# A change to a kernel

A Trainium2 kernel in raw Bass. Each change is traced through the code before it is run; then its result is given, and at the end why.

## The inputs

From the reference program:

~~~python
kernel_name = 'mk_macaron_d1_jaxref_r4_e38fba'
_drawn_inputs = setup_inputs
def setup_inputs(seed: int=0):
    np.random.seed(seed)
    _w = jnp.asarray
    def _L0_attn_setup():
        import jax, jax.numpy as jnp
        import numpy as np
        EMBED_DIM = 256
        NUM_HEADS = 16
        QKV_DIM = EMBED_DIM // NUM_HEADS
        BATCH = 4
        SEQ_LEN = 512
        key = jax.random.key(seed)
        k_x, k_wqkv, k_wout = jax.random.split(key, 3)
        scale_in = 1.0 / np.sqrt(EMBED_DIM)
        X = jax.random.normal(k_x, (BATCH, SEQ_LEN, EMBED_DIM), dtype=jnp.float32)
        W_qkv = jax.random.normal(k_wqkv, (EMBED_DIM, 3 * EMBED_DIM), dtype=jnp.float32) * scale_in
        b_qkv = jnp.zeros((3 * EMBED_DIM,), dtype=jnp.float32)
        W_out = jax.random.normal(k_wout, (EMBED_DIM, EMBED_DIM), dtype=jnp.float32) * scale_in
        b_out = jnp.zeros((EMBED_DIM,), dtype=jnp.float32)
        return {'X': X, 'W_qkv': W_qkv, 'b_qkv': b_qkv, 'W_out': W_out, 'b_out': b_out}
    _L0_attn_in = _L0_attn_setup()
    def _L0_ffn_setup():
        import jax, jax.numpy as jnp
        import numpy as np
        TOP_K = 2
        key = jax.random.key(seed)
        k1, k2, k3, k4 = jax.random.split(key, 4)
        B, T, D, F, E = (2, 256, 256, 512, 8)
        x = jax.random.normal(k1, (B, T, D), dtype=jnp.float32)
        Wg = jax.random.normal(k2, (D, E), dtype=jnp.float32) * 0.02
        W1 = jax.random.normal(k3, (E, D, F), dtype=jnp.float32) * 0.02
        W2 = jax.random.normal(k4, (E, F, D), dtype=jnp.float32) * 0.02
        return {'x': x, 'Wg': Wg, 'W1': W1, 'W2': W2}
    _L0_ffn_in = _L0_ffn_setup()
    _d = {'L0_attn_X': _L0_attn_in['X'], 'L0_attn_W_qkv': _L0_attn_in['W_qkv'], 'L0_attn_b_qkv': _L0_attn_in['b_qkv'], 'L0_attn_W_out': _L0_attn_in['W_out'], 'L0_attn_b_out': _L0_attn_in['b_out'], 'L0_ffn_Wg': _L0_ffn_in['Wg'], 'L0_ffn_W1': _L0_ffn_in['W1'], 'L0_ffn_W2': _L0_ffn_in['W2']}
    _x0 = _d['L0_attn_X']
    _d['L0_attn_X'] = jax.random.normal(jax.random.fold_in(jax.random.key(seed), 1), (8, 512, 256), dtype=_x0.dtype)
    del _x0
    return _d
def setup_inputs(seed=0):
    import zlib
    import numpy as np
    out = dict(_drawn_inputs(seed))
    spreads = {'L0_attn_b_qkv': (0.0, 0.1), 'L0_attn_b_out': (0.0, 0.1)}
    factors = {}
    for name, (base, spread) in spreads.items():
        noise = np.random.default_rng([zlib.crc32(name.encode()), seed]).standard_normal(out[name].shape)
        drawn = base * np.exp(spread * noise) if base else spread * noise
        out[name] = jnp.asarray(drawn.astype(out[name].dtype))
    for name, factor in factors.items():
        out[name] = (out[name] * factor).astype(out[name].dtype)
    return out
~~~

## The kernel

This version passes the check below. Parts that the changes do not touch are left out, as marked.

~~~python
from contextlib import ExitStack
import numpy as np
import concourse.bass as bass
from concourse import mybir
P = 128
F32 = mybir.dt.float32
F32R = mybir.dt.float32r
U32 = mybir.dt.uint32
I32 = mybir.dt.int32
ACT = mybir.ActivationFunctionType
ALU = mybir.AluOpType
AXX = mybir.AxisListType.X
ds = bass.ds
def macaron_kernel(nc, x_in, w_qkv, b_qkv, w_out, b_out, w_gate, w1, w2, out):
    B, S, D = x_in.shape
    E, _, F = w1.shape
    H = 16
    DH = D // H
    TPB = S // P
    T = B * TPB
    DC = D // P
    FC = F // P
    G4 = TPB * E
    REGION = T * P + P
    TILES = -(-(2 * T + E - 1) // 4) * 4
# ... lines 26 to 28 left out
    N = T * P
    META = 4
    DX = D + META
    TOK, E0, W0, W1 = (D + n for n in range(META))
    SPARE = E * REGION
    LOGIT_SCALE = 1.0 / float(np.sqrt(DH))
    assert S == 512 and D == 256 and E == 8 and TPB == 4
    x_tok = x_in.rearrange("b (i p) d -> p (b i) d", p=P)
    out_tok = out.rearrange("(t p) d -> p t d", p=P)
    xs_dram = nc.dram_tensor("xs_lists", [SPARE + P, DX], F32, kind="Internal").ap()
    x1_dram = nc.dram_tensor("x_after_ffn0", [N + P, D], F32, kind="Internal").ap()
    x1_tok = x1_dram.rearrange("(t p) d -> p t d", p=P)
    qk_dram = nc.dram_tensor("qk_parts", [2, 4, P, S], F32, kind="Internal").ap()
    with ExitStack() as ctx:
        def sb(name, shape, dt=F32):
# ... lines 44 to 50 stand in the diff
        qst = sb("qst", [P, 3, PAIRS, S], F32R)
        probs = w2s[:].rearrange("p e c d -> p (e c d)").rearrange("p (r s) -> p r s", s=S)
        vs = sb("vs", [P, 3, TPB, H, VW])
        osb = sb("osb", [P, 2, S])
        attn = sb("attn", [P, 2, TPB, P])
        xT = sb("xT", [P, DC, S])
        wqkv = sb("wqkv", [P, DC, 3, D])
        wout = sb("wout", [P, DC, D])
        wg = sb("wg", [P, DC, E])
        parts = sb("parts", [P, 4 * S + 8 * META], F32R)
        bcol = sb("bcol", [P, 2, 2])
        bv = sb("bv", [P, H, DH])
        bo = sb("bo", [P, D])
# ... lines 64 to 79 left out
        le = attn_flat[:, 0:TILES * E].rearrange("p (j e) -> p j e", e=E)
        lep = osb_flat[:, 0:TILES * E].rearrange("p (j e) -> p j e", e=E)
        rowf, tmpj = (attn_flat[:, TILES * (E + n):TILES * (E + n + 1)] for n in range(2))
        xsT = xT[:].rearrange("p c s -> p (c s)")[:, 0:2 * D].rearrange("p (r d) -> p r d", r=2)
        ysb = attn[:].rearrange("p a q n -> p (a q n)")[:, 0:4 * D].rearrange("p (r d) -> p r d", r=4)
        stats = sb("stats", [P, TPB, 6])
# ... lines 86 to 92 left out
        i8 = sb("i8", [P, TPB, 8], U32)
# ... lines 94 to 103 left out
        slot = sb("slot", [P, TPB, 2], U32)
        e_i = sb("e_i", [P, E], I32)
        e_f = sb("e_f", [P, E])
        e_base = sb("e_base", [P, E])
        j_f = sb("j_f", [P, TILES])
        cnt = sb("cnt", [P, E])
        cnt_i = sb("cnt_i", [P, E], I32)
        nt = sb("nt", [P, E])
        zero8 = sb("zero8", [P, E])
        ends = sb("ends", [P, E])
        start128 = sb("start128", [P, E])
        abase = sb("abase", [P, E])
        dbase = sb("dbase", [P, E])
        pad = sb("pad", [P, E], I32)
        exp_tab = sb("exp_tab", [P, TILES], I32)
        row_tab = sb("row_tab", [P, TILES], I32)
        tok_i = sb("tok_i", [P, T + 1], I32)
# ... lines 121 to 130 stand in the diff
        s_x = sem("x_loaded")
        s_w = sem("ffn_weights_loaded")
        s_wg = sem("gate_weights_loaded")
        s_small = sem("small_weights_loaded")
        s_sorted = sem("qkv_columns_sorted")
        s_iota = sem("iotas_made")
        s_const = sem("constants_made")
        s_dve0 = sem("dve_constants_made")
        class Norm:
            def __init__(self, n):
                self.stats = sem(n + "_stats")
                self.mv = sem(n + "_mean_var")
                self.veps = sem(n + "_var_eps")
                self.rstd = sem(n + "_rstd")
                self.nmr = sem(n + "_neg_mean_rstd")
                self.xn = sem(n + "_rows")
# ... lines 147 to 149 left out
        class Route:
            def __init__(self, n, at):
                self.norm = Norm(n)
                self.lg_at, self.rank_at = at
                self.lg = sem(n + "_logits")
                self.d = sem(n + "_dve_step")
                self.gap = sem(n + "_gap_ready")
                self.exp = sem(n + "_gap_exp")
                self.cum = sem(n + "_counts_ready")
                self.rank = sem(n + "_ranks")
                self.slot = sem(n + "_slots")
                self.sent = sem(n + "_rows_sent")
                self.free = sem(n + "_rows_free")
# ... lines 163 to 168 stand in the diff
            def __init__(self, n):
                self.ld = [sem(f"{n}_rows_loaded{r}") for r in range(4)]
                self.tp = sem(n + "_rows_transposed")
                self.xT = sem(n + "_rowsT_copied")
                self.h = sem(n + "_hidden_made")
                self.relu = sem(n + "_hidden_relu")
                self.hTp = sem(n + "_hidden_transposed")
                self.hT = sem(n + "_hiddenT_copied")
                self.y = sem(n + "_y_made")
                self.idx = sem(n + "_row_tokens")
# ... lines 179 to 185 stand in the diff
        x0, x1 = Expert("x0"), Expert("x1")
        s_spare = sem("spare_tile_written")
        s_x1 = sem("x1_loaded")
        s_res = [sem(f"residual_placed{l}") for l in range(2)]
        s_qk = sem("qk_products")
        s_hi = sem("qk_hi")
        s_lo = sem("qk_lo")
        s_v = sem("v_products")
        s_vs = sem("v_copied")
        s_part = sem("parts_stored")
        s_ld = [sem(f"stack_loaded{c}") for c in range(2)]
        s_bias = sem("out_bias_added")
        s_mm = sem("max_scores")
        s_red = sem("max_reduced")
        s_mtr = sem("max_transposed")
        s_mev = sem("max_negated")
        s_mrow = [sem(f"max_row_placed{c}") for c in range(2)]
        s_sc = sem("scores")
        s_exp = sem("exps")
        s_pv = sem("pv")
        s_oev = sem("heads_copied")
        s_otr = sem("heads_transposed")
        s_rec = sem("sums_inverted")
        s_at = sem("heads_normalised")
        s_ptr = sem("attn_transposed")
        s_pev0 = sem("attnT0_copied")
# ... lines 212 to 225 stand in the diff
            apart(eng)
            for i in range(TPB):
                nc.vector.bn_aggr(mv[:, i, :], stats[:, i, :]).then_inc(n.mv, 1)
            eng.wait_ge(n.mv, TPB * b + TPB)
            nc.vector.tensor_scalar(veps[:], mv[:, :, 1], 1e-5, None, ALU.add).then_inc(n.veps, 1)
        def dve_stats(eng, n, b):
            for i in range(TPB):
                dve_stats_tile(eng, n, b, i)
            dve_aggregate(eng, n, b)
        def dve_rows(eng, n, b, xn, xn_free=None):
            eng.wait_ge(n.rstd, b + 1)
            nc.vector.scalar_tensor_tensor(nmr[:], mv[:, :, 0], -1.0, rstd[:], ALU.mult, ALU.mult
                                           ).then_inc(n.nmr, 1)
            if xn_free is not None:
# ... lines 240 to 246 stand in the diff
            dve_stats(eng, n, b)
            dve_rows(eng, n, b, xn, xn_free)
        def pool_norm(eng, n, b):
            eng.wait_ge(n.veps, b + 1)
            nc.gpsimd.tensor_tensor(rstd[:], veps[:], mhalf[:], ALU.pow).then_inc(n.rstd, 1)
        def pe_norm(eng, n, b, xn, chunks=range(DC), banks=(0, 1)):
            eng.wait_ge(n.xn, TPB * b + TPB)
            for c in chunks:
                for i in range(TPB):
                    mm = nc.tensor.transpose(ps[:, banks[c], i * P:(i + 1) * P], xn[:, i, c * P:(c + 1) * P],
                                             ident[:])
                mm.then_inc(n.tp, 1)
        def act_norm(eng, n, b, bank=0):
            eng.wait_ge(n.tp, 2 * b + 1)
            nc.scalar.copy(xT[:, 0, :], ps[:, bank, :]).then_inc(n.ev0, 1)
        def dve_norm_copy(eng, n, b, bank=1):
            eng.wait_ge(n.tp, 2 * b + 2)
            nc.vector.tensor_copy(xT[:, 1, :], ps[:, bank, :]).then_inc(n.ev1, 1)
        def pe_logits(eng, r, b):
            eng.wait_ge(r.norm.ev0, b + 1)
            eng.wait_ge(r.norm.ev1, b + 1)
# ... lines 268 to 286 left out
        def dve_top2(eng, r, b):
# ... lines 288 to 292 left out
            apart(eng)
# ... lines 294 to 296 left out
            apart(eng)
            for i in range(TPB):
                nc.vector.max_index(i8[:, i, :], m8[:, i, :], lg[:, i, :]).then_inc(r.d, 1)
            nc.vector.tensor_tensor(gap[:], m8[:, :, 1], m8[:, :, 0], ALU.subtract).then_inc(r.gap, 1)
        def dve_onehots(eng, r, b):
# ... lines 302 to 305 left out
            nc.vector.tensor_tensor(
                oh[:], i8f[:].unsqueeze(3).broadcast_to([P, TPB, 2, E]),
                e_f[:].unsqueeze(1).unsqueeze(1).broadcast_to([P, TPB, 2, E]), ALU.is_equal).then_inc(r.d, 1)
            eng.wait_ge(r.d, base + 3 + 2 * TPB)
            nc.vector.tensor_tensor(both[:], oh[:, :, 0, :], oh[:, :, 1, :], ALU.add).then_inc(r.d, 1)
        def dve_counts(eng, r, b):
            base = NSTEP * b
            eng.wait_ge(r.d, base + 4 + 2 * TPB)
            for i in range(TPB):
                nc.vector.tensor_tensor(cum[:, i + 1, :], cum[:, i, :], both[:, i, :], ALU.add).then_inc(r.cum, 1)
                eng.wait_ge(r.cum, TPB * b + i + 1)
        def dve_weights(eng, r, b, xn):
            base = NSTEP * b
            eng.wait_ge(r.exp, b + 1)
            nc.vector.tensor_scalar(gden[:], gexp[:], 2.0, 2.0, ALU.mult, ALU.add).then_inc(r.d, 1)
# ... lines 321 to 323 left out
            apart(eng)
            nc.vector.tensor_copy(xn[:, :, TOK:TOK + 1], tok[:, ds(b * TPB, TPB)].unsqueeze(2)).then_inc(r.slot, 1)
            nc.vector.tensor_copy(xn[:, :, E0:E0 + 1], i8f[:, :, 0:1]).then_inc(r.slot, 1)
            nc.vector.tensor_copy(xn[:, :, W0:W0 + 1], grec[:].unsqueeze(2)).then_inc(r.slot, 1)
            nc.vector.tensor_tensor(xn[:, :, W1:W1 + 1], grec[:].unsqueeze(2), gexp[:].unsqueeze(2), ALU.mult
                                    ).then_inc(r.slot, 1)
        def dve_slots(eng, r, b):
            eng.wait_ge(r.rank, b + 1)
            apart(eng)
            bank, at = r.rank_at
            rkv = ps[:, bank, at:at + G4].rearrange("p (i e) -> p i e", e=E)
            nc.vector.tensor_tensor(rk_base[:], rkv, e_base[:].unsqueeze(1).broadcast_to([P, TPB, E]), ALU.add
# ... lines 336 to 338 left out
            nc.vector.tensor_tensor(pick[:], oh[:], rk_base[:].unsqueeze(2).broadcast_to([P, TPB, 2, E]), ALU.mult
                                    ).then_inc(r.slot, 1)
            eng.wait_ge(r.slot, NSLOT * b + 7)
            if live_b(b, 1):
                if r is r0:
                    eng.wait_ge(r.sent, SENT * b)
                else:
                    eng.wait_ge(r.free, b + 1)
            with nc.allow_low_precision(reason="row numbers below 2**24, exact in float32"):
                nc.vector.tensor_reduce(slot[:], pick[:], AXX, ALU.add).then_inc(r.slot, 1)
        def pool_send(eng, r, b, xn):
            eng.wait_ge(r.slot, NSLOT * b + 8)
            apart(eng)
            for i in range(TPB):
                for k in range(2):
                    nc.gpsimd.indirect_dma_start(
                        out=xs_dram[:, :],
                        out_offset=bass.IndirectOffsetOnAxis(
                            ap=slot[:, i, k:k + 1], axis=0),
                        in_=xn[:, i, :], in_offset=None).then_inc(r.sent, 16)
        SENT = 16 * 2 * TPB
        def pe_total(eng, r):
            eng.wait_ge(r.cum, TPB * B)
            eng.wait_ge(r.slot, NSLOT * B)
            nc.tensor.matmul(ps[:, 2, 0:E], ones[:], cum[:, TPB, :], start=True, stop=True).then_inc(r.total, 1)
        def dve_tables(eng, r):
            n = [0]
            def step(ins):
                ins.then_inc(r.t, 1)
                n[0] += 1
                eng.wait_ge(r.t, n[0])
            eng.wait_ge(r.total, 1)
            step(nc.vector.tensor_copy(cnt[:], ps[:, 2, 0:E]))
            nc.vector.tensor_tensor(pad[:], cnt[:], e_base[:], ALU.add).then_inc(r.pad_ready, 1)
            step(nc.vector.tensor_scalar(cnt_i[:], cnt[:], float(P - 1), None, ALU.add))
            step(nc.vector.tensor_scalar(cnt_i[:], cnt_i[:], 7, None, ALU.arith_shift_right))
            step(nc.vector.tensor_copy(nt[:], cnt_i[:]))
            step(nc.vector.tensor_tensor_scan(ends[:], nt[:], zero8[:], 0.0, ALU.add, ALU.add))
            step(nc.vector.tensor_tensor(start128[:], ends[:], nt[:], ALU.subtract))
            step(nc.vector.tensor_scalar(start128[:], start128[:], float(P), None, ALU.mult))
            step(nc.vector.tensor_tensor(abase[:], e_base[:], start128[:], ALU.subtract))
            step(nc.vector.memset(dbase[:], 0.0))
            step(nc.vector.tensor_tensor(dbase[:, 0:E - 1], abase[:, 1:E], abase[:, 0:E - 1], ALU.subtract))
            step(nc.vector.tensor_tensor(le, ends[:].unsqueeze(1).broadcast_to([P, TILES, E]),
                                         j_f[:].unsqueeze(2).broadcast_to([P, TILES, E]), ALU.is_le))
            step(nc.vector.tensor_reduce(ef[:], le, AXX, ALU.add))
            step(nc.vector.tensor_scalar(exp_tab[:], ef[:], float(E - 1), None, ALU.min))
            step(nc.vector.tensor_tensor(lep, le, dbase[:].unsqueeze(1).broadcast_to([P, TILES, E]), ALU.mult))
            step(nc.vector.tensor_reduce(tmpj, lep, AXX, ALU.add))
            step(nc.vector.scalar_tensor_tensor(rowf, j_f[:], float(P), tmpj, ALU.mult, ALU.add))
            step(nc.vector.tensor_scalar(tmpj, rowf, -1.0, float(SPARE), ALU.mult, ALU.add))
# ... lines 390 to 396 stand in the diff
                row = eng.value_load(pad[0:1, e:e + 1], min_val=0, max_val=E * REGION - P)
                eng.dma_start(xs_dram[ds(row, P), :], pad_rows[:]).then_inc(r.pad, 16)
            eng.wait_ge(r.pad, 16 * E)
            eng.wait_ge(r.sent, SENT * B)
        def expert_engines(q, r):
            STEPS = TILES + 6
            def steps(eng, body):
                for i in range(8):
                    body(i, i % 4)
                with eng.Fori(2, TILES // 4) as it:
                    for u in range(4):
                        body(it * 4 + u, u)
                for i in range(TILES, STEPS):
                    body(i, i % 4)
            def live(i, k):
                return not isinstance(i, int) or 0 <= i - k < TILES
            def ge(eng, s, v):
                if not isinstance(v, int) or v > 0:
                    eng.wait_ge(s, v)
            def turns(i, u, back):
                if isinstance(i, int):
                    return 16 * ((i - back) // 4 + 1)
                return (i - u) * 4 + 16 * ((u - back) // 4 + 1)
            def sp(eng):
                sp_pads(eng, r)
                eng.wait_ge(r.tabs, 1)
                def body(i, u):
                    if live(i, 0):
                        ge(eng, q.tp, i - 3)
                        ge(eng, q.w, i - 3)
                        apart(eng)
                        row = eng.value_load(row_tab[0:1, ds(i, 1)], min_val=0, max_val=SPARE)
                        eng.dma_start(xs[:, u, :], xs_dram[ds(row, P), :]).then_inc(q.ld[u], 16)
                steps(eng, body)
            def pe(eng):
                eng.wait_ge(r.tabs, 1)
                eng.wait_ge(s_w, 32 * E if q is x0 else 48 * E)
                def weights_of(tile):
                    return eng.value_load(exp_tab[0:1, ds(tile, 1)], min_val=0, max_val=E - 1)
                def body(i, u):
# ... lines 437 to 443 left out
                    if live(i, 1):
# ... lines 445 to 448 left out
                        for c in range(DC):
                            mm = nc.tensor.matmul(ps[:, 2 + w, :], xsT[:, w, c * P:(c + 1) * P],
                                                  w1s[:, ds(e, 1), c:c + 1, :].rearrange("p a b f -> p (a b f)"),
# ... lines 452 to 461 left out
                    if live(i, 3):
# ... lines 463 to 465 left out
                        ge(eng, q.ysb, i - 4)
                        for c in range(FC):
                            mm = nc.tensor.matmul(ps[:, 6 + w, 0:D], hidT[:, w, c * P:(c + 1) * P],
                                                  w2s[:, ds(e, 1), c:c + 1, :].rearrange("p a b f -> p (a b f)"),
# ... lines 470 to 472 left out
            def act(eng):
                def body(i, u):
                    if live(i, 0):
                        eng.wait_ge(q.tp, i + 1)
                        ge(eng, q.h, i - 1)
                        nc.scalar.copy(xsT[:, u % 2, :], ps[:, u % 2, 0:D]).then_inc(q.xT, 1)
                    if live(i, 1):
                        w = (u + 1) % 2
                        ge(eng, q.h, i)
                        ge(eng, q.hTp, i - 2)
                        nc.scalar.activation(hid[:, w, :], ps[:, 2 + w, :], ACT.Relu).then_inc(q.relu, 1)
                steps(eng, body)
            def dve(eng):
                def body(i, u):
                    if live(i, 2):
                        w = u % 2
                        ge(eng, q.hTp, i - 1)
                        ge(eng, q.y, i - 3)
                        nc.vector.tensor_copy(hidT[:, w, :], ps[:, 4 + w, :]).then_inc(q.hT, 1)
                    if live(i, 3):
# ... lines 493 to 500 stand in the diff
                        eng.wait_ge(q.ld[u], turns(i, u, 0))
                        apart(eng)
                        nc.vector.tensor_copy(tidx[:, ds(i, 1)], xs[:, u, TOK:TOK + 1]).then_inc(q.idx, 1)
                        nc.vector.tensor_scalar(wsel[:, ds(i, 1)], xs[:, u, E0:E0 + 1], ef[:, ds(i, 1)],
                                                xs[:, u, W0:W0 + 1], ALU.is_equal, ALU.mult).then_inc(q.sel, 1)
                        eng.wait_ge(q.sel, i + 1)
                        nc.vector.tensor_tensor(wrow[:, ds(i, 1)], wsel[:, ds(i, 1)], xs[:, u, W1:W1 + 1], ALU.max
# ... lines 508 to 528 stand in the diff
            eng.wait_ge(s_x1, b * 16 + 16)
            dve_stats(eng, npr, b)
        def dve_early_rows(eng, b):
            def free():
                if live_b(b, 1):
                    eng.wait_ge(s_part, 128 * b)
                if live_b(b, 2):
                    eng.wait_ge(r1.free, b - 1)
            dve_rows(eng, npr, b, xn_p, free)
        def dve_prep(eng, b, bb):
            dve_norm_copy(eng, npr, b)
            if bb is not None:
                dve_normalise(eng, 4 * bb + 3, 1, 1)
            for c in range(2):
                for n in range(2):
                    eng.wait_ge(s_hi, 4 * b + 2 * c + n + 1)
                    nc.vector.scalar_tensor_tensor(
                        part[:, 2 * n + 1, :], ps[:, n, :], bcol[:, c, n:n + 1],
                        part[:, 2 * n, :].bitcast(F32), ALU.add, ALU.subtract).then_inc(s_lo, 1)
                eng.wait_ge(s_v, 2 * b + c + 1)
                nc.vector.tensor_tensor(
                    vs[:, vbuf(b), 2 * c:2 * c + 2, :, 0:DH],
                    ps[:, 2 + c, :].rearrange("p (i h d) -> p i h d", i=2, h=H),
                    bv[:].unsqueeze(1).broadcast_to([P, 2, H, DH]), ALU.add).then_inc(s_vs, 1)
                if c == 0 and bb is not None:
                    dve_attnT(eng, bb)
        def act_prep(eng, b, bb):
            act_norm(eng, npr, b)
            for c in range(2):
                if c == 1 and bb is not None:
                    act_attnT(eng, bb)
                for n in range(2):
                    eng.wait_ge(s_qk, 4 * b + 2 * c + n + 1)
                    if n == 0 and (c or live_b(b, 1)):
# ... lines 563 to 565 left out
        def pe_prep(eng, b, bb):
            if live_b(b, 1):
# ... lines 568 to 574 left out
            for c in range(2):
# ... lines 576 to 584 left out
                if c and live_b(b, 1):
                    eng.wait_ge(s_mev, 2 * b - 1)
                for i in range(2 * c, 2 * c + 2):
                    o = ps[:, 2 + i // 2, (i % 2) * D:(i % 2) * D + D]
# ... lines 589 to 593 left out
        def sp_parts(eng, b, c):
            if live_b(b, 1):
                eng.wait_ge(s_ld[c], LOADS * b)
                apart(eng)
# ... lines 598 to 603 left out
        def sp_stack(eng, b, c, u3):
            if not isinstance(b, int) or 2 * b + c >= 3:
# ... lines 606 to 618 left out
        def live_b(b, n):
            return b >= n if isinstance(b, int) else True
# ... lines 621 to 624 left out
        def pe_pv(eng, b, c, m):
# ... lines 626 to 628 left out
            if kt == 0 and (g or c or live_b(b, 1)):
                eng.wait_ge(s_oev, 2 * (2 * b + c) + g)
            for hh in range(4):
                h = c * HU + 4 * g + hh
                mm = nc.tensor.matmul(ps[32 * hh:32 * hh + VW, O_BANK, :], vs[:, vbuf(b), kt, h, :],
# ... lines 634 to 643 left out
        def pe_unit(eng, b, c, nxt, routed=None):
# ... lines 645 to 649 left out
            def maxima(t):
                if nxt is None or t >= 32:
                    return
                if t % 2 == 0 and (t >= 4 or ncx or live_b(nb, 1)):
                    eng.wait_ge(s_red, 16 * NU + t // 2 - 1)
                if t == 3 and (ncx or live_b(nb, 1)):
# ... lines 656 to 661 left out
            if b is not None:
                eng.wait_ge(s_mrow[c], 32 * b + 32)
                if c == 0:
                    eng.wait_ge(s_vs, 2 * b + 2)
                    if not (isinstance(b, int) and b == 0):
                        eng.wait_ge(s_x2, 2 * b)
            for s in range(32):
# ... lines 669 to 671 left out
                if s >= 2 or c or live_b(b, 1):
# ... lines 673 to 683 left out
                if routed is not None:
                    if s == 13:
                        eng.wait_ge(s_at, 2 * U)
                        pe_norm(eng, r1.norm, routed, xn_p, chunks=(0,), banks=(7, 7))
                    if s == 16:
                        eng.wait_ge(r1.norm.ev0, routed + 1)
                        pe_norm(eng, r1.norm, routed, xn_p, chunks=(1,), banks=(7, 7))
                    if s == 20:
                        pe_logits(eng, r1, routed)
                    if s == 27:
                        pe_ranks(eng, r1, routed)
                if s == 30:
                    if routed is not None:
                        eng.wait_ge(r1.slot, NSLOT * routed + 6)
                    if c or live_b(b, 1):
# ... lines 699 to 706 left out
        def act_unit(eng, b, c, nxt, routed=None):
            U = None if b is None else 2 * b + c
            def heads_copy(g):
                eng.wait_ge(s_pv, 8 * U + 4 * g + 4)
                if not (isinstance(U, int) and 2 * U + g < 2):
                    eng.wait_ge(s_otr, 2 * U + g - 1)
                nc.scalar.copy(osb[:, g, :], ps[:, O_BANK, :]).then_inc(s_oev, 1)
            if b is not None:
                for s in range(32):
                    eng.wait_ge(s_sc, 32 * U + s + 1)
                    if s >= 16 or c or live_b(b, 1):
# ... lines 718 to 722 left out
                    if routed is not None and s == 14:
                        act_norm(eng, r1.norm, routed, bank=7)
                    if routed is not None and s == 24:
                        act_route(eng, r1, routed)
            if nxt is not None:
# ... lines 728 to 730 left out
                if live_b(nb, 1) or ncx:
# ... lines 732 to 743 left out
        def dve_normalise(eng, n, c, g):
            eng.wait_ge(s_otr, n + 1)
            o = ps[:, T_BANK, :].rearrange("p (q h w) -> p q h w", q=TPB, h=4)
            if not (isinstance(n, int) and n == 0):
                eng.wait_ge(s_at, n)
            nc.vector.reciprocal(rs[:].unsqueeze(3), o[:, :, :, DH:DH + 1]).then_inc(s_rec, 1)
            eng.wait_ge(s_rec, n + 1)
            dst = attn[:, c, :, 64 * g:64 * g + 64].rearrange("p q (h d) -> p q h d", h=4)
            nc.vector.tensor_tensor(dst, o[:, :, :, 0:DH], rs[:].unsqueeze(3).broadcast_to([P, TPB, 4, DH]),
                                    ALU.mult).then_inc(s_at, 1)
        def dve_unit(eng, b, c, nxt, routed=None, early=None):
            U = None if b is None else 2 * b + c
            for j in range(16):
                if nxt is not None:
                    nb, ncx, nu4 = nxt
                    NU = 2 * nb + ncx
                    if j == 0 and (ncx or live_b(nb, 1)):
# ... lines 761 to 764 left out
                    nc.vector.tensor_reduce(dst, ps[:, bk:bk + 2, :].unsqueeze(2), AXX, ALU.max
                                            ).then_inc(s_red, 1)
                if early is not None:
                    if j in (9, 10, 13, 14):
                        i = (9, 10, 13, 14).index(j)
                        if i == 0:
                            eng.wait_ge(s_x1, early * 16 + 16)
# ... lines 772 to 774 left out
                if routed is not None:
                    if j < 4:
                        dve_stats_tile(eng, r1.norm, routed, j)
                    if j == 4:
                        dve_aggregate(eng, r1.norm, routed)
                    if j == 5:
                        dve_rows(eng, r1.norm, routed, xn_p, lambda: eng.wait_ge(
                            s_part, min(128 * B, 128 * (routed + 3)) if isinstance(routed, int)
                            else 128 * (routed + 3)))
                    if j == 9:
                        dve_norm_copy(eng, r1.norm, routed, bank=7)
                    if j == 11:
                        dve_top2(eng, r1, routed)
                    if j == 12:
                        dve_onehots(eng, r1, routed)
                    if j == 13:
                        dve_counts(eng, r1, routed)
                        dve_weights(eng, r1, routed, xn_p)
                    if j == 14:
                        dve_slots(eng, r1, routed)
# ... lines 795 to 813 left out
            nc.vector.tensor_copy(osb[:, 1, :], ps[:, 5, :]).then_inc(s_pev1, 1)
        def pe_project(eng, b):
            eng.wait_ge(s_pev0, b + 1)
            eng.wait_ge(s_pev1, b + 1)
            for i in range(TPB):
                o = ps[:, 4 + i // 2, (i % 2) * D:(i % 2) * D + D]
                for k in range(DC):
                    mm = nc.tensor.matmul(o, osb[:, k, i * P:(i + 1) * P], wout[:, k, :],
                                          start=(k == 0), stop=(k == DC - 1))
                if i % 2:
                    mm.then_inc(s_prj, 1)
        def dve_project(eng, b):
# ... lines 826 to 832 stand in the diff
        def pool_post(eng, b):
            pool_norm(eng, r1.norm, b)
            pool_send(eng, r1, b, xn_p)
            eng.wait_ge(r1.sent, SENT * b + SENT)
            eng.sem_inc(r1.free, 1)
        modulo = {}
        def vbuf(b):
            return b % 3 if isinstance(b, int) else modulo[id(b)]
        def ubuf(b, c):
            return (2 * vbuf(b) + c) % 3
        kept = []
        def attention(eng, prep, unit, project):
            def turn(b, before, after):
                unit(before, 1, (b, 0, ubuf(b, 0)), None, after)
                if after is not None:
                    prep(after, before)
                project(before, after)
                unit(b, 0, (b, 1, ubuf(b, 1)), before, None)
            prep(0, None)
            unit(None, 0, (0, 0, ubuf(0, 0)), None, 1)
            prep(1, None)
            unit(0, 0, (0, 1, ubuf(0, 1)), None, None)
            with eng.Fori(0, (B - 2) // 3) as it:
                for j in range(3):
                    numbers = [it * 3 + (1 + j + d) if 1 + j + d else it * 3 for d in (0, -1, 1)]
                    for v, d in zip(numbers, (0, -1, 1)):
                        modulo[id(v)] = (1 + j + d) % 3
                    kept.append(numbers)
                    turn(*numbers)
            turn(B - 1, B - 2, None)
# ... lines 863 to 873 stand in the diff
                eng.wait_ge(s_x, g * 16 + 32)
                dve_stats(eng, r0.norm, g + 1)
            for stage in (dve_top2, dve_onehots, dve_counts):
                stage(eng, r0, g)
            dve_weights(eng, r0, g, xn0[par])
            if more:
                dve_rows(eng, r0.norm, g + 1, xn0[1 - par],
                         (lambda: eng.wait_ge(r0.sent, SENT * g)) if live_b(g, 1) else None)
            dve_slots(eng, r0, g)
            if more:
                dve_norm_copy(eng, r0.norm, g + 1)
        def pool_route0(eng, g, par, more):
            if more:
                pool_norm(eng, r0.norm, g + 1)
            pool_send(eng, r0, g, xn0[par])
        def act_route0(eng, g, par, more):
            act_route(eng, r0, g)
            if more:
                act_norm(eng, r0.norm, g + 1)
        def pe_route0(eng, g, par, more):
            if live_b(g, 1):
                eng.wait_ge(r0.slot, NSLOT * g)
            pe_ranks(eng, r0, g)
            if more:
                pe_norm(eng, r0.norm, g + 1, xn0[1 - par])
# ... lines 899 to 908 stand in the diff
                eng.dma_start(wout[:], w_out.rearrange("(c p) n -> p c n", p=P)).then_inc(s_small, 16)
                bq = b_qkv.rearrange("(c h n d) -> n c h d", c=2, n=3, d=DH)
                for n in range(2):
                    for c in range(2):
                        for h in range(HU):
                            eng.dma_start(bcol[DH * h:DH * h + DH, c, n:n + 1],
                                          bq[n, c, h].unsqueeze(1)).then_inc(s_small, 16)
                eng.dma_start(bv[:], b_qkv.rearrange("(o h n d) -> n o h d", o=1, n=3, d=DH)[2]
                              .broadcast_to([P, H, DH])).then_inc(s_small, 16)
                eng.dma_start(bo[:], b_out.rearrange("(o d) -> o d", o=1).broadcast_to([P, D])
                              ).then_inc(s_small, 16)
            w1_rows, w2_rows = (w.rearrange("e (c p) f -> p e c f", p=P) for w in (w1, w2))
            with eng.Fori(0, E) as e:
                eng.dma_start(w1s[:, ds(e, 1)], w1_rows[:, ds(e, 1)]).then_inc(s_w, 16)
                eng.dma_start(w2s[:, ds(e, 1)], w2_rows[:, ds(e, 1)]).then_inc(s_w, 16)
                eng.wait_ge(s_w, e * 32 + 32)
                apart(eng)
            eng.dma_start(x1_dram[0:N, :], x_in.rearrange("b s d -> (b s) d")).then_inc(s_res[0], 16)
            eng.wait_ge(s_dve0, NCONST)
            eng.dma_start(xs_dram[SPARE:SPARE + P, :], pad_rows[:]).then_inc(s_spare, 16)
# ... lines 929 to 935 stand in the diff
                    sp_stack(eng, b, c, ubuf(b, c))
            def unit(b, c, nxt, routed, early):
                if early is not None:
# ... lines 939 to 946 stand in the diff
            eng.wait_ge(s_pv, 8 * 2 * B)
            with eng.Fori(0, E) as e:
                eng.dma_start(w2s[:, ds(e, 1)], w2_rows[:, ds(e, 1)]).then_inc(s_w, 16)
                eng.wait_ge(s_w, e * 16 + (32 * E + 16))
# ... lines 951 to 957 stand in the diff
            nc.gpsimd.iota(j_i[:], pattern=[[1, TILES]], base=0, channel_multiplier=0).then_inc(s_iota, 1)
            nc.gpsimd.memset(ident[:], 0.0).then_inc(s_iota, 1)
            nc.gpsimd.memset(ones[:], 1.0).then_inc(s_iota, 1)
            nc.gpsimd.iota(tok_i[:], pattern=[[P, T + 1]], base=0, channel_multiplier=1).then_inc(s_iota, 1)
            nc.gpsimd.memset(mhalf[:], -0.5).then_inc(s_const, 1)
            eng.sem_inc(r1.free, 1)
            eng.wait_ge(s_iota, 5)
            nc.gpsimd.affine_select(out=ident[:], in_=ident[:], compare_op=ALU.not_equal, fill=1.0, base=0,
                                    pattern=[[-1, P]], channel_multiplier=1).then_inc(s_const, 1)
            nc.gpsimd.affine_select(out=upper[:], in_=ones[:], compare_op=ALU.is_gt, fill=0.0, base=0,
                                    pattern=[[1, P]], channel_multiplier=-1).then_inc(s_const, 1)
            eng.wait_ge(s_const, 3)
            pool_norm(eng, r0.norm, 0)
# ... lines 971 to 978 left out
            for par in range(2):
                row = 64 * par + 3 * DH
                nc.gpsimd.tensor_copy(
                    kst[:].rearrange("p u (g r) s -> p r (u g) s", r=2)[:, par],
                    ident[:, row:row + 1].unsqueeze(2).broadcast_to([P, 3 * PAIRS, S])).then_inc(s_sorted, 1)
            nc.gpsimd.memset(vs[:], 1.0).then_inc(s_sorted, 1)
            eng.wait_ge(s_res[0], 16)
# ... lines 986 to 993 left out
            pool_post(eng, B - 1)
            eng.wait_ge(s_res[1], 16 * B)
            e1[4](eng, out)
        @block.scalar
        def _(eng):
            with nc.allow_non_contiguous_dma(reason="bias columns"):
                eng.dma_start(wg[:], w_gate.rearrange("(c p) e -> p c e", p=P)).then_inc(s_wg, 16)
            act_norm(eng, r0.norm, 0)
# ... lines 1002 to 1006 left out
            act_norm(eng, r1.norm, B - 1, bank=7)
            act_route(eng, r1, B - 1)
            e1[2](eng)
        @block.tensor
        def _(eng):
            eng.wait_ge(s_const, 3)
            eng.wait_ge(s_dve0, NCONST)
            eng.wait_ge(s_wg, 16)
            pe_norm(eng, r0.norm, 0, xn_p)
            pe_logits(eng, r0, 0)
            route0(eng, lambda g, par, more: pe_route0(eng, g, par, more))
            eng.wait_ge(s_small, SMALL)
            pe_total(eng, r0)
            e0[1](eng)
            eng.wait_ge(s_sorted, 3 * DC + 3)
            eng.wait_ge(x0.ysb, TILES)
            for done in (x0.xT, x0.relu, x0.hT):
                eng.wait_ge(done, TILES)
            eng.wait_ge(s_dve0, NCONST + 1)
# ... lines 1026 to 1042 left out
            pe_norm(eng, r1.norm, B - 1, xn_p, chunks=(0,), banks=(7, 7))
            eng.wait_ge(r1.norm.ev0, B)
            pe_norm(eng, r1.norm, B - 1, xn_p, chunks=(1,), banks=(7, 7))
            pe_logits(eng, r1, B - 1)
            pe_ranks(eng, r1, B - 1)
            pe_total(eng, r1)
            e1[1](eng)
        @block.vector
        def _(eng):
            eng.wait_ge(s_iota, 5)
            nc.vector.tensor_copy(e_f[:], e_i[:]).then_inc(s_dve0, 1)
            nc.vector.tensor_copy(tok[:], tok_i[:]).then_inc(s_dve0, 1)
            nc.vector.memset(pad_rows[:], 0.0).then_inc(s_dve0, 1)
# ... lines 1056 to 1066 stand in the diff
            dve_norm(eng, r0.norm, 0, xn_p)
            dve_norm_copy(eng, r0.norm, 0)
            route0(eng, lambda g, par, more: dve_route0(eng, g, par, more))
            dve_tables(eng, r0)
            e0[3](eng)
            eng.wait_ge(x0.ysb, TILES)
            nc.vector.memset(ps[:, O_BANK, :], 0.0).then_inc(s_dve0, 1)
            eng.wait_ge(s_small, SMALL)
            dve_early_stats(eng, 0)
            dve_early_rows(eng, 0)
            def prep(b, bb):
                dve_prep(eng, b, bb)
            def project(b, nb):
# ... lines 1080 to 1084 left out
            dve_norm(eng, r1.norm, B - 1, xn_p, lambda: eng.wait_ge(r1.free, B))
            dve_norm_copy(eng, r1.norm, B - 1, bank=7)
            for stage in (dve_top2, dve_onehots, dve_counts):
                stage(eng, r1, B - 1)
            dve_weights(eng, r1, B - 1, xn_p)
            dve_slots(eng, r1, B - 1)
            dve_tables(eng, r1)
# ... lines 1092 to 1109 left out
~~~

## The check

Each version is built for the chip and then run in the instruction-level simulator with its race detector on. The run must end, and the outputs must be finite and agree with the reference within bounds. A version can fail by a data race, a semaphore race, a deadlock, NaN or inf, wrong values, a read of memory that it has not written, or a refusal by the build. The simulator fills memory that was never written with NaN and refuses most reads of bytes that still belong to an earlier tile.

## Change 1, to the kernel above

~~~diff
--- before.py
+++ after.py
@@ -44,7 +44,7 @@
             return ctx.enter_context(nc.sbuf_tensor(name, shape, dt))
         def sem(name):
             return ctx.enter_context(nc.semaphore(name))
-        x = sb("x", [P, T, D])
+        x = sb("x", [P, 3 * TPB, D])
         w1s = sb("w1s", [P, E, DC, F])
         w2s = sb("w2s", [P, E, FC, D])
         kst = sb("kst", [P, 3, HU, S], F32R)
@@ -121,10 +121,14 @@
         tok = sb("tok", [P, T + 1])
         pad_rows = sb("pad_rows", [P, DX])
         tidx = sb("tidx", [P, TILES], U32)
+        spare_idx = sb("spare_idx", [P, 1], U32)
         wsel = sb("wsel", [P, TILES])
         wrow = sb("wrow", [P, TILES])
         ef = sb("ef", [P, TILES])
         j_i = sb("j_i", [P, TILES], I32)
+        j_odd = sb("j_odd", [P, TILES])
+        before_i = sb("before_i", [P, TILES], I32)
+        done_tab = sb("done_tab", [P, TILES], I32)
         ps = ctx.enter_context(nc.psum_tensor("ps", [P, 8, 512], F32))
         O_BANK, T_BANK, M_BANK = 6, 7, 3
         wraw = vs[:].rearrange("p u t h w -> p (u t h w)")[:, 0:DC * 3 * D].rearrange("p (c n) -> p c n", c=DC)
@@ -163,6 +167,7 @@
                 self.total = sem(n + "_totals")
                 self.t = sem(n + "_table_step")
                 self.tabs = sem(n + "_tables_ready")
+                self.done = sem(n + "_earlier_experts_counted")
                 self.pad = sem(n + "_pads_sent")
                 self.pad_ready = sem(n + "_pad_rows_ready")
         class Expert:
@@ -179,7 +184,7 @@
                 self.sel = sem(n + "_row_weight_picked")
                 self.w = sem(n + "_row_weights")
                 self.ysb = sem(n + "_y_weighted")
-                self.add = sem(n + "_y_added")
+                self.add = [sem(f"{n}_y_added_{w}") for w in ("even", "odd")]
         r0 = Route("r0", at=((2, 0), (3, 0)))
         r1 = Route("r1", at=((7, 0), (7, 64)))
         npr = Norm("pr")
@@ -212,14 +217,14 @@
         s_pev1 = sem("attnT1_copied")
         s_prj = sem("projected")
         s_x2 = sem("attention_added")
-        NCONST = 11
+        NCONST = 14
         SMALL = 16 * (2 + 4 * HU + 2)
         block = ctx.enter_context(nc.Block())
         def apart(eng):
             eng.nop(nofuse=True)
         def dve_stats_tile(eng, n, b, i):
             apart(eng)
-            nc.vector.bn_stats(stats[:, i, :], x[:, ds(b * TPB + i, 1), :].rearrange("p o d -> p (o d)")
+            nc.vector.bn_stats(stats[:, i, :], x[:, vbuf(b) * TPB + i, :]
                                ).then_inc(n.stats, 1)
         def dve_aggregate(eng, n, b):
             eng.wait_ge(n.stats, TPB * b + TPB)
@@ -240,7 +245,7 @@
                 xn_free()
             eng.wait_ge(n.nmr, b + 1)
             for i in range(TPB):
-                nc.vector.tensor_scalar(xn[:, i, 0:D], x[:, ds(b * TPB + i, 1), :].rearrange("p o d -> p (o d)"),
+                nc.vector.tensor_scalar(xn[:, i, 0:D], x[:, vbuf(b) * TPB + i, :],
                                         rstd[:, i:i + 1], nmr[:, i:i + 1], ALU.mult, ALU.add
                                         ).then_inc(n.xn, 1)
         def dve_norm(eng, n, b, xn, xn_free=None):
@@ -390,7 +395,13 @@
             step(nc.vector.tensor_tensor(tmpj, tmpj, le[:, :, E - 1], ALU.mult))
             nc.vector.tensor_tensor(row_tab[:], rowf, tmpj, ALU.add).then_inc(r.tabs, 1)
             nc.vector.memset(cum[:, 0, :], 0.0).then_inc(r.tabs, 1)
+            step(nc.vector.tensor_tensor(lep, le, nt[:].unsqueeze(1).broadcast_to([P, TILES, E]), ALU.mult))
             eng.wait_ge(r.tabs, 2)
+            step(nc.vector.tensor_reduce(tmpj, lep, AXX, ALU.add))
+            step(nc.vector.tensor_tensor(before_i[:], tmpj, j_odd[:], ALU.add))
+            step(nc.vector.tensor_scalar(before_i[:], before_i[:], 1, None, ALU.arith_shift_right))
+            nc.vector.tensor_scalar(done_tab[:], before_i[:], 16.0, 16.0, ALU.mult, ALU.add).then_inc(r.done, 1)
+            eng.wait_ge(r.done, 1)
         def sp_pads(eng, r):
             eng.wait_ge(r.pad_ready, 1)
             for e in range(E):
@@ -493,8 +504,10 @@
                         w, v = (u + 1) % 2, (u + 1) % 4
                         ge(eng, q.y, i - 2)
                         ge(eng, q.w, i - 2)
-                        if not isinstance(i, int) or i >= 7:
-                            eng.wait_ge(q.add, (i - 6) * 16)
+                        if not isinstance(i, int):
+                            eng.wait_ge(q.add[w], (i - u) * 8 + 16 * ((u - 3) // 2))
+                        elif i >= 7:
+                            eng.wait_ge(q.add[w], 16 * ((i - 3) // 2))
                         nc.vector.tensor_scalar(ysb[:, v, :], ps[:, 6 + w, 0:D], wrow[:, ds(i - 3, 1)], None, ALU.mult
                                                 ).then_inc(q.ysb, 1)
                     if live(i, 0):
@@ -508,21 +521,33 @@
                                                 ).then_inc(q.w, 1)
                 steps(eng, body)
             def pool(eng, total):
+                for add in q.add:
+                    nc.gpsimd.indirect_dma_start(
+                        out=total[:, :], out_offset=bass.IndirectOffsetOnAxis(ap=spare_idx[:, 0:1], axis=0),
+                        in_=pad_rows[:, 0:D], in_offset=None, compute_op=ALU.add).then_inc(add, 16)
+                for add in q.add:
+                    eng.wait_ge(add, 16)
+                eng.wait_ge(r.done, 1)
                 for j in range(TILES):
+                    own, other = q.add[j % 2], q.add[1 - j % 2]
                     eng.wait_ge(q.idx, j + 1)
                     eng.wait_ge(q.ysb, j + 1)
-                    if j:
-                        eng.wait_ge(q.add, 16 * j)
+                    if j >= 2:
+                        eng.wait_ge(own, 16 * (j // 2) + 16)
+                    earlier = eng.value_load(done_tab[0:1, j:j + 1], min_val=16, max_val=8 * TILES + 16)
+                    eng.wait_ge(other, earlier)
+                    apart(eng)
                     nc.gpsimd.indirect_dma_start(
                         out=total[:, :], out_offset=bass.IndirectOffsetOnAxis(ap=tidx[:, j:j + 1], axis=0),
-                        in_=ysb[:, j % 4, :], in_offset=None, compute_op=ALU.add).then_inc(q.add, 16)
-                eng.wait_ge(q.add, 16 * TILES)
+                        in_=ysb[:, j % 4, :], in_offset=None, compute_op=ALU.add).then_inc(own, 16)
+                for add in q.add:
+                    eng.wait_ge(add, 8 * TILES + 16)
             return sp, pe, act, dve, pool
         e0, e1 = expert_engines(x0, r0), expert_engines(x1, r1)
         def pool_early(eng, b):
             pool_norm(eng, npr, b)
             eng.wait_ge(npr.xn, TPB * b + TPB)
-            xb = x[:, ds(b * TPB, TPB), :]
+            xb = x[:, vbuf(b) * TPB:vbuf(b) * TPB + TPB, :]
             nc.gpsimd.tensor_tensor(xb, xb, bo[:].unsqueeze(1).broadcast_to([P, TPB, D]), ALU.add
                                     ).then_inc(s_bias, 1)
         def dve_early_stats(eng, b):
@@ -826,7 +851,7 @@
             eng.wait_ge(s_bias, b + 1)
             for j in range(2):
                 eng.wait_ge(s_prj, 2 * b + j + 1)
-                xb = x[:, ds(b * TPB + 2 * j, 2), :]
+                xb = x[:, vbuf(b) * TPB + 2 * j:vbuf(b) * TPB + 2 * j + 2, :]
                 nc.vector.tensor_tensor(xb, ps[:, 4 + j, :].rearrange("p (i d) -> p i d", i=2), xb, ALU.add
                                         ).then_inc(s_x2, 1)
             eng.wait_ge(s_x2, 2 * b + 2)
@@ -863,11 +888,8 @@
             unit(B - 1, 1, None, None, None)
             project(B - 1, None)
         def route0(eng, turn):
-            turn(0, 0, True)
-            with eng.Fori(0, (B - 2) // 2) as it:
-                turn(it * 2 + 1, 1, True)
-                turn(it * 2 + 2, 0, True)
-            turn(B - 1, (B - 1) % 2, False)
+            for g in range(B):
+                turn(g, g % 2, g < B - 1)
         xn0 = (xn_p, xn_q)
         def dve_route0(eng, g, par, more):
             if more:
@@ -899,10 +921,12 @@
                 pe_logits(eng, r0, g + 1)
         @block.sync
         def _(eng):
-            with eng.Fori(0, B) as g:
-                eng.dma_start(x[:, ds(g * TPB, TPB), :], x_tok[:, ds(g * TPB, TPB), :]).then_inc(s_x, 16)
+            for g in range(B):
+                if g >= 3:
+                    eng.wait_ge(r0.norm.xn, TPB * (g - 2))
+                eng.dma_start(x[:, g % 3 * TPB:g % 3 * TPB + TPB, :], x_tok[:, g * TPB:g * TPB + TPB, :]
+                              ).then_inc(s_x, 16)
                 eng.wait_ge(s_x, g * 16 + 16)
-                apart(eng)
             with nc.allow_non_contiguous_dma(reason="bias columns"):
                 eng.dma_start(wraw,
                               w_qkv.rearrange("(c p) n -> p c n", p=P)).then_inc(s_small, 16)
@@ -929,7 +953,11 @@
             eng.wait_ge(s_spare, 16)
             e0[0](eng)
             def load(b):
-                eng.dma_start(x[:, ds(b * TPB, TPB), :], x1_tok[:, ds(b * TPB, TPB), :]).then_inc(s_x1, 16)
+                if live_b(b, 3):
+                    eng.wait_ge(r1.free, b - 1)
+                    apart(eng)
+                eng.dma_start(x[:, vbuf(b) * TPB:vbuf(b) * TPB + TPB, :], x1_tok[:, ds(b * TPB, TPB), :]
+                              ).then_inc(s_x1, 16)
             def prep(b, _):
                 for c in range(2):
                     sp_parts(eng, b, c)
@@ -939,8 +967,12 @@
                     load(early)
             def project(b, nb):
                 eng.wait_ge(s_x2, 2 * b + 2)
-                eng.dma_start(out_tok[:, ds(b * TPB, TPB), :], x[:, ds(b * TPB, TPB), :]).then_inc(s_res[1], 16)
-            eng.wait_ge(x0.add, 16 * TILES)
+                eng.dma_start(out_tok[:, ds(b * TPB, TPB), :],
+                              x[:, vbuf(b) * TPB:vbuf(b) * TPB + TPB, :]).then_inc(s_res[1], 16)
+                eng.wait_ge(s_res[1], 16 * b + 16)
+                apart(eng)
+            for add in x0.add:
+                eng.wait_ge(add, 8 * TILES + 16)
             apart(eng)
             load(0)
             attention(eng, prep, unit, project)
@@ -951,7 +983,8 @@
                 apart(eng)
             e1[0](eng)
             eng.wait_ge(s_res[1], 16 * B)
-            eng.wait_ge(x1.add, 16 * TILES)
+            for add in x1.add:
+                eng.wait_ge(add, 8 * TILES + 16)
         @block.gpsimd
         def _(eng):
             nc.gpsimd.iota(e_i[:], pattern=[[1, E]], base=0, channel_multiplier=0).then_inc(s_iota, 1)
@@ -1056,11 +1089,15 @@
             nc.vector.tensor_copy(j_f[:], j_i[:]).then_inc(s_dve0, 1)
             nc.vector.memset(zero8[:], 0.0).then_inc(s_dve0, 1)
             nc.vector.memset(cum[:, 0, :], 0.0).then_inc(s_dve0, 1)
+            parity = j_odd[:].rearrange("p (j w) -> p w j", w=2)
+            for w in range(2):
+                nc.vector.memset(parity[:, w, :], float(w)).then_inc(s_dve0, 1)
             nc.vector.memset(qst[:].bitcast(F32), 0.0).then_inc(s_dve0, 1)
             nc.vector.memset(mzero[:], 0.0).then_inc(s_dve0, 1)
             nc.vector.memset(ps[:, O_BANK, :], 0.0).then_inc(s_dve0, 1)
-            eng.wait_ge(s_dve0, 9)
+            eng.wait_ge(s_dve0, 11)
             nc.vector.tensor_scalar(e_base[:], e_f[:], float(REGION), None, ALU.mult).then_inc(s_dve0, 1)
+            nc.vector.tensor_copy(spare_idx[:], tok[:, T:T + 1]).then_inc(s_dve0, 1)
             nc.vector.tensor_copy(pad_rows[:, TOK:TOK + 1], tok[:, T:T + 1]).then_inc(s_dve0, 1)
             eng.wait_ge(s_dve0, NCONST)
             eng.wait_ge(s_x, 16)
~~~

### Trace

1. The diff in order.
   - `x` shrinks to 12 tile columns; new `spare_idx`, `j_odd`, `before_i`, `done_tab`.
   - New semaphore `r.done`; `q.add` becomes an even/odd pair; NCONST goes 11 to 14.
   - Stats, rows, bias, projection, loads and stores index `x` by `vbuf(b) * TPB`.
   - `dve_tables` gains five operations, four of them after `row_tab`.
   - The `ysb` reuse wait is split by parity. `pool` gains two dummy accumulates and a register-valued wait.
   - `route0` and the first x load are unrolled. `load` waits for `r1.free`, and SP waits for each output store.
   - Vector startup writes `j_odd` and `spare_idx`.

2. Space and sizes. `x` loses 20*256*4 = 20480 bytes per partition, and the new tables add well under 2 KiB. B=8 and T=32, so TILES = ceil(71/4)*4 = 72. Space falls.

3. Is the first x ring safe? Block 3 enters slot 0 after `r0.norm.xn >= 4*(3-2)` = 4, when block 0's four rows are written. Block 7 waits for 20, the end of block 4, also slot 1. Stats precede those rows through `mv`, `veps` and `rstd`. `eng.wait_ge(s_x, g * 16 + 32)` still guards each reader after block 0, and `eng.wait_ge(s_x, 16)` guards block 0's.

4. Is the attention ring safe? `turn(b, b-1, b+1)` loads b+1 into the slot of b-2. The wait is `r1.free >= b`. That semaphore starts at 1 and is b after `pool_post(b-2)`. The route of b-2 ran in turn b-1, so this wait does not depend on later SP work. First guarded values: load(2) inside the loop waits for 1, load(3) for 2, load(7) for 6. The output store of b-2 was waited for with `eng.wait_ge(s_res[1], 16 * b + 16)`, and bias is behind `s_x2`. The loop values keep their objects in `kept`, so `modulo[id(b)]` resolves; (1+j+d)%3 equals b%3 because the loop adds multiples of 3. This ring closes.

5. Startup counts. Before: nine increments, then `e_base` and the pad token, 11. Two parity memsets make the middle wait 11, and `spare_idx` makes the total 14. `tok` is complete before `spare_idx` reads it. The token there is 4096+p, a legal spare row because pad rows already use it. No uninitialised operand appears.

6. New table arithmetic. `lep = le * nt` sums the tiles of all experts ended by j, called before. For odd j the other parity has (before+1)>>1 earlier tiles; for even j it has before>>1. `done_tab` is 16 times that plus 16, and the extra 16 is the dummy. With before=5, j=7 waits for even tiles 0, 2, 4: 16*3+16 = 64. Correct. `tmpj` is overwritten only after `eng.wait_ge(r.tabs, 2)`, so `row_tab` has already read it.

7. Does moving `lep` past `r.tabs` matter? SP and PE may start once `r.tabs >= 1`, while DVE still uses `lep` in `osb`. Whether `hid` or another expert buffer shares `osb` stands in lines left out, so no finding rests here.

8. `ysb` reuse. Tile i-3 replaces tile i-7. At i=7, w=0: wait 16*(4//2) = 32, dummy plus tile 0. At i=8, w=1: 16*(5//2) = 32, dummy plus tile 1. In the loop with it=2, i=8, u=0: 64+16*(-2) = 32, the same. At i=11, u=3: 64+0 = 64, and tile 4 is even entry three, dummy plus 3 = 64. At i=74: 16*35 = 560, dummy plus tiles up to 67, correct.

9. Semaphore counts in `pool`. At j=2 own wait is 32, so one accumulate per parity is in flight. At j=71 it is 16*35+16 = 576. The end is 8*72+16 = 592 = 16*37. A target cannot be filled by a second DMA on the same semaphore, so this is no semaphore race.

10. Do accumulates that may overlap touch different rows? Tile j waits for its own parity and all earlier experts. Within one live expert a token occurs once, and pads occur only in the last tile with distinct rows N+p. Live tiles are therefore disjoint.

11. What of the dead tiles? The 8192 assignments take 64 to 71 tiles after rounding eight experts, leaving at least one dead tile and usually several. Take a total of 68. Tiles 68 to 71 all read the spare list, whose tokens are N+p. Tile 69 waits for odd tiles through 67 (own = 16*34+16 = 560) and other >= 16*((68+1)>>1)+16 = 560, which means even tiles through 66. Tile 68 would make even 576, and tile 69 does not wait for it. Tiles 68 and 69 can accumulate into the same 128 rows together.

12. The two dummy operations show this without any data assumption. Both use `ap=spare_idx[:, 0:1]` and `compute_op=ALU.add` on `total`, one incrementing even and the other odd. The waits `eng.wait_ge(add, 16)` are in a second loop, after both are issued. Each reads and writes rows 4096..4223. The Trainium skill's DMA page says accumulates hold nothing between read and write, and that the same queue does not order two DMAs; only the completion semaphore does. No such wait stands between them.

13. Does the added value of zero close it? It makes dummy values harmless, and the spare rows are not a result, so the model's values should survive. The accesses remain two unordered read-modify-writes of equal bytes. Whether the detector resolves indirect DRAM rows is not shown. The passing `pool_send` overlaps scatters only to different rows, so it fits a row-exact detector as well as a blind one.

14. Weighing. Rings, counts and parity arithmetic close. The first conflict met is the dummy pair in `x1_dram`'s spare rows, present on every run; dead tiles repeat it later. The forecast is a data race, with doubt over how indirect accumulates are tracked.

Verdict before the run: it fails with a data race (chance of passing: 45 in 100).

### Result

The version failed with a data race.

~~~text
RaceCondition: Single-core race (core 0)
READ(x_after_ffn0) without proper synchronization with prior op WRITE(x_after_ffn0) that updates x0_y_added_even to 16, but this READ only waited on x0_y_added_even >= 0. Both are SDMA packets (numbered per (queue, engine) ring, over the whole run, in the order their producers registered them): prior is packet #64 on SWDGE queue 0 (qPoolDynamic) engine 0; current is packet #65 on SWDGE queue 0 (qPoolDynamic) engine 0: same ring (engine 0), but no packet from #64 up to (not including) #65 carries DMB, and a bit on the later packet itself orders nothing before it. Remedy: DMB on the earlier pack [cut]
Prior Instruction I-1557 :  PL DMACopy out=[dt.float32@x_after_ffn0_set:[[256, 4224], [1, 256]]] in=[dt.float32@pad_rows_set:[[260, 128], [1, 256]], dt.uint32@spare_idx_set:[[1, 128], [1, 1]], R[Pool_last_index_1555]] queue=qPoolDynamic mode=Copy oob_is_err=True cce_op=AluOpType.add single_packet=False ant_dge_precooked=False  update:S[x0_y_added_even]+=16
Current Instruction I-1560 :  PL DMACopy out=[dt.float32@x_after_ffn0_set:[[256, 4224], [1, 256]]] in=[dt.float32@pad_rows_set:[[260, 128], [1, 256]], dt.uint32@spare_idx_set:[[1, 128], [1, 1]], R[Pool_last_index_1558]] queue=qPoolDynamic mode=Copy oob_is_err=True cce_op=AluOpType.add single_packet=False ant_dge_precooked=False  update:S[x0_y_added_odd]+=16
~~~

## Trying a fix

Step 12 names this fault: I-1557 raises x0_y_added_even, I-1560 raises x0_y_added_odd without waiting, on x_after_ffn0; the message's remedy is cut. Order the dummies, and step 11's dead tiles likewise. Step 7's late `lep` is likely unsafe if `hid` shares `osb`; tables move before `r.tabs`.

~~~diff
--- before.py
+++ after.py
@@ -394,12 +394,14 @@
             step(nc.vector.tensor_scalar(tmpj, rowf, -1.0, float(SPARE), ALU.mult, ALU.add))
             step(nc.vector.tensor_tensor(tmpj, tmpj, le[:, :, E - 1], ALU.mult))
+            step(nc.vector.tensor_tensor(lep, le, nt[:].unsqueeze(1).broadcast_to([P, TILES, E]), ALU.mult))
+            step(nc.vector.tensor_reduce(wsel[:], lep, AXX, ALU.add))
+            step(nc.vector.tensor_tensor(wrow[:], j_f[:], le[:, :, E - 1], ALU.mult))
+            step(nc.vector.tensor_tensor(wsel[:], wsel[:], wrow[:], ALU.max))
+            step(nc.vector.tensor_tensor(before_i[:], wsel[:], j_odd[:], ALU.add))
+            step(nc.vector.tensor_scalar(before_i[:], before_i[:], 1, None, ALU.arith_shift_right))
+            nc.vector.tensor_scalar(done_tab[:], before_i[:], 16.0, 16.0, ALU.mult, ALU.add).then_inc(r.done, 1)
             nc.vector.tensor_tensor(row_tab[:], rowf, tmpj, ALU.add).then_inc(r.tabs, 1)
             nc.vector.memset(cum[:, 0, :], 0.0).then_inc(r.tabs, 1)
-            step(nc.vector.tensor_tensor(lep, le, nt[:].unsqueeze(1).broadcast_to([P, TILES, E]), ALU.mult))
             eng.wait_ge(r.tabs, 2)
-            step(nc.vector.tensor_reduce(tmpj, lep, AXX, ALU.add))
-            step(nc.vector.tensor_tensor(before_i[:], tmpj, j_odd[:], ALU.add))
-            step(nc.vector.tensor_scalar(before_i[:], before_i[:], 1, None, ALU.arith_shift_right))
-            nc.vector.tensor_scalar(done_tab[:], before_i[:], 16.0, 16.0, ALU.mult, ALU.add).then_inc(r.done, 1)
             eng.wait_ge(r.done, 1)
         def sp_pads(eng, r):
@@ -526,5 +528,4 @@
                         out=total[:, :], out_offset=bass.IndirectOffsetOnAxis(ap=spare_idx[:, 0:1], axis=0),
                         in_=pad_rows[:, 0:D], in_offset=None, compute_op=ALU.add).then_inc(add, 16)
-                for add in q.add:
                     eng.wait_ge(add, 16)
                 eng.wait_ge(r.done, 1)
~~~

Each dummy completes before the next is issued. A dead tile's `before` becomes j, so it waits for every earlier tile; tile 71 reaches 16*36+16 = 592, the register's limit. `wsel` and `wrow` serve as scratch before their expert use, so no space is added and `r.tabs` still reaches 2. The main doubts are a fault in the `x` rings or in left-out lines, and how the detector treats waits on register values. Chance of passing: 66 in 100.

The patched version passed the check.

The run confirms that the patched version passes; it was not run on a chip. The patch cures the fault: dummies and dead tiles now run one at a time, live overlap across parities stays. No hunk was tested alone. Moving the tables before `r.tabs` rests on a guess about left-out lines and gives up the overlap of that arithmetic with the experts' start; this fault did not need it.

## Why change 1 failed

The deciding rule is on the Trainium skill's DMA page: an accumulate reads its destination and writes it later, and nothing holds the bytes in between, even on one ring; a kernel orders a second accumulate of the same bytes by waiting on the first one's completion semaphore. Before the change, one semaphore and `eng.wait_ge(q.add, 16 * j)` put every accumulate behind the last, and there were no dummies.

On a chip the overlap is real, but for this pair no used value would change. The addend is the zero columns of `pad_rows`, and the printed lines load only token rows from `x1_tok` (not run).

The trace in hindsight. Step 12 decided it. Step 1 is false in "four of them after `row_tab`": all five added operations follow `row_tab`, and four follow `eng.wait_ge(r.tabs, 2)`. Step 11's dead-tile race was not reached by the failing run; the patched version lacks it, since tile 69 now waits for 16 * 35 + 16 = 576 on the even semaphore. Step 13's doubt whether indirect rows are tracked is settled: the pair was flagged, while the patched version still lets live tiles of opposite parity overlap on different rows. Step 7 rests on left-out lines, and no run showed a fault there.

To carry over. When one accumulate semaphore is split in two, check every pair that may now be in flight for shared rows, including priming transfers and dead tiles that all target the spare rows, and find the completion wait between any two that share rows.
